# A change to a kernel

A Trainium2 kernel in Tile for eight cores. Each change is traced through the code before it is run; then its result is given, and at the end why.

## The inputs

From the reference program:

~~~python
kernel_name = 'mk_prb_d2_jaxref_r4_9a1ab1'
~~~

The reference program's inputs, by name, type and shape, before any split over the cores:

~~~text
L0_attn_x: bfloat16 [4, 1024, 256]
L0_attn_Wq: bfloat16 [256, 256]
L0_attn_Wk: bfloat16 [256, 256]
L0_attn_Wv: bfloat16 [256, 256]
L0_ffn_Wr: bfloat16 [256, 8]
L0_ffn_br: bfloat16 [8]
L0_ffn_W1: bfloat16 [8, 256, 1024]
L0_ffn_b1: bfloat16 [8, 1024]
L0_ffn_W2: bfloat16 [8, 1024, 256]
L0_ffn_b2: bfloat16 [8, 256]
L1_attn_W_qkv: bfloat16 [256, 768]
L1_attn_W_out: bfloat16 [256, 256]
L1_ffn_W_r: bfloat16 [256, 256]
L1_ffn_W_k: bfloat16 [256, 256]
L1_ffn_W_v: bfloat16 [256, 256]
L1_ffn_mu_r: bfloat16 [256]
L1_ffn_mu_k: bfloat16 [256]
~~~

## The kernel

This version passes the check below.

~~~python
import numpy as np
import ml_dtypes
import concourse.bass as bass
from concourse import mybir
from concourse.kernels.custom_comms.mesh import tile_mesh_allgather_device
from concourse.kernels.custom_comms.operand import get_peer_info
from concourse.libnrt import PhysicalAddress
from concourse.replica_groups import logical_to_physical_core_id
BF = mybir.dt.bfloat16
F32 = mybir.dt.float32
I32 = mybir.dt.int32
U32 = mybir.dt.uint32
OP = mybir.AluOpType
AF = mybir.ActivationFunctionType
AX = mybir.AxisListType
GROUPS = [list(range(8))]
NEG = -1.0e30
C = 192
MC = 128
RC = C - MC
EPS = 1e-5
def input_shard_spec():
    return {"L0_attn_x": (("core_a", "core_b"), None, None)}
def _own_chunk(p, j):
    return 2 * j + ((j + p) & 1)
def _tables():
    bf = ml_dtypes.bfloat16
    P = np.arange(128)
    ident = np.eye(128, dtype=np.float32)
    tri = (P[:, None] < P[None, :]).astype(np.float32)
    ones = np.ones((128, 128), np.float32)
    iota = np.broadcast_to(np.arange(1, C + 1, dtype=np.float32), (128, C))
    hm = (P[:, None] // 16 == np.arange(8)[None, :]).astype(np.float32)
    stat = np.concatenate([ident, tri, ones, iota, hm], axis=1).astype(bf)
    junk = np.zeros((128, 16), np.float32)
    for e in range(8):
        junk[:, 2 * e] = 1025 + e * C + P
        junk[:, 2 * e + 1] = 1025 + (e - 1 + P // RC) * C + MC + P % RC
    i8 = np.broadcast_to(np.arange(8, dtype=np.float32), (128, 8))
    tch = np.broadcast_to(256.0 * np.arange(4, dtype=np.float32), (128, 4))
    statf = np.concatenate([i8, tch, (P + 1.0)[:, None], np.full((128, 1), EPS), junk], axis=1).astype(np.float32)
    diag = np.where(P[None, :] <= P[:, None], 0.0, NEG)
    inv = 1.0 / 500000.0 ** (np.arange(0, 16, 2, dtype=np.float32) / 16)
    masks, fdyn = [], []
    for r in range(8):
        p = r & 1
        mk = []
        for jp in range(2):
            vis = ((jp + p) & 1) == 1
            mk.append(np.concatenate([diag, np.full((128, 128), 0.0 if vis else NEG)], axis=1))
        masks.append(np.concatenate(mk, axis=1))
        ck = []
        for j in range(4):
            t = (_own_chunk(p, j) * 128 + P).astype(np.float32)
            fr = t[:, None] * inv[None, :]
            em = np.concatenate([fr, fr], axis=1)
            ck.append(np.concatenate([np.cos(em), -np.sin(fr), np.sin(fr)], axis=1))
        ck = np.concatenate(ck, axis=1)
        cT, sT = [], []
        for j in range(4):
            t = (_own_chunk(p, j) * 128 + np.arange(128)).astype(np.float32)
            fr = inv[P % 8][:, None] * t[None, :]
            cT.append(np.cos(fr))
            sT.append(np.sin(fr))
        cT = np.concatenate(cT, axis=1)
        sT = np.concatenate(sT, axis=1)
        odd = np.array([(j + p) & 1 for j in range(4)] * 2, np.float32)
        odd = np.broadcast_to(np.concatenate([odd, 1 - odd]), (128, 16))
        fdyn.append(np.concatenate([ck, cT, sT, odd], axis=1))
    return (
        stat,
        statf,
        np.stack(masks).astype(bf),
        np.stack(fdyn).astype(bf),
    )
def kernel(tc, ins, outs):
    nc = tc.nc
    V, S, G, T, SP = nc.vector, nc.scalar, nc.gpsimd, nc.tensor, nc.sync
    out = outs[0]
    stat_n, statf_n, mask_n, fdyn_n = _tables()
    stat_d = nc.inline_tensor(stat_n, name="tab_stat")
    statf_d = nc.inline_tensor(statf_n, name="tab_statf")
    mask_d = nc.inline_tensor(mask_n, name="tab_mask")
    fdyn_d = nc.inline_tensor(fdyn_n, name="tab_fdyn")
    ydst = nc.dram_tensor("ydst", [1025 + 8 * C, 256], BF)
    with tc.sbuf_pool(name="wp", bufs=1) as wp, tc.sbuf_pool(name="rp", bufs=2) as rp, \
            tc.psum_pool(name="pp", bufs=1) as pp:
        def W(shape, dt, name):
            return wp.tile(shape, dt, name=name)
        def PS(shape, dt, tag="mm"):
            return pp.tile(shape, dt, name=tag, tag=tag, bufs=4)
        pid = SP.partition_id()
        par = pid % 2
        stat = W([128, 384 + C + 8], BF, "stat")
        S.dma_start(out=stat[:, 0:128], in_=stat_d[:, 0:128])
        xt = W([128, 2, 2, 2, 256], BF, "xt")
        xv = ins["L0_attn_x"][0, :, :].rearrange("(jj k h r) d -> r jj k h d", jj=2, k=2, h=2)
        def load_x(k, o):
            h = par if (k + o) % 2 == 0 else 1 - par
            SP.dma_start(out=xt[:, :, k, o, :], in_=xv[:, :, k, bass.ds(h, 1), :].rearrange("r jj o d -> r jj (o d)"))
        load_x(0, 0)
        load_x(1, 0)
        load_x(0, 1)
        load_x(1, 1)
        xs = xt[:, :, :, :, :].rearrange("r jj k o d -> r (jj k) o d")
        def load_sq(key, name, n=256, eng=SP):
            t = W([128, 2, n], BF, name)
            eng.dma_start(out=t[:], in_=ins[key][:, :].rearrange("(k p) e -> p k e", p=128))
            return t
        wr = W([128, 2, 8], BF, "wr")
        S.dma_start(out=wr[:], in_=ins["L0_ffn_Wr"][:, :].rearrange("(k p) e -> p k e", p=128))
        S.dma_start(out=stat[:, 128:384 + C + 8], in_=stat_d[:, 128:384 + C + 8])
        statf = W([128, 30], F32, "statf")
        S.dma_start(out=statf[:], in_=statf_d[:, :])
        wq = load_sq("L0_attn_Wq", "wq", eng=S)
        wk = load_sq("L0_attn_Wk", "wk", eng=S)
        br = W([128, 8], BF, "br")
        G.dma_start(out=br[:], in_=ins["L0_ffn_br"][:].rearrange("(o e) -> o e", o=1).to_broadcast([128, 8]))
        b1r = W([64, 128], BF, "b1r")
        G.dma_start(out=b1r[:], in_=ins["L0_ffn_b1"][:, :].rearrange("e (c p) -> (e c) p", p=128))
        mur = W([4, 128], BF, "mur")
        G.dma_start(out=mur[0:2, :], in_=ins["L1_ffn_mu_r"][:].rearrange("(c p) -> c p", p=128))
        G.dma_start(out=mur[2:4, :], in_=ins["L1_ffn_mu_k"][:].rearrange("(c p) -> c p", p=128))
        ident = stat[:, 0:128]
        tri = stat[:, 128:256]
        ones = stat[:, 256:384]
        iota = stat[:, 384:384 + C]
        hm = stat[:, 384 + C:384 + C + 8]
        mask = W([128, 2, 256], BF, "mask")
        SP.dma_start(out=mask[:], in_=mask_d[bass.ds(pid, 1), :, :].rearrange("o p (a k) -> (o p) a k", a=2))
        zero = W([128, 256], BF, "zero")
        G.memset(zero[:], 0.0)
        w1 = [wp.tile([128, 2, 1024], BF, name=f"w1_{e}", tag=f"w1_{e}") for e in range(8)]
        w2 = [W([128, 8, 256], BF, f"w2_{e}") for e in range(8)]
        def load_w(e):
            SP.dma_start(out=w1[e][:], in_=ins["L0_ffn_W1"][e, :, :].rearrange("(k p) h -> p k h", p=128))
            SP.dma_start(out=w2[e][:], in_=ins["L0_ffn_W2"][e, :, :].rearrange("(c p) d -> p c d", p=128))
        load_w(0)
        load_w(1)
        SP.dma_start(out=ydst[1:1025, :].rearrange("(p n) d -> p n d", n=8),
                     in_=zero[:].unsqueeze(1).to_broadcast([128, 8, 256]))
        wv = load_sq("L0_attn_Wv", "wv")
        b2 = W([8, 256], BF, "b2")
        SP.dma_start(out=b2[:], in_=ins["L0_ffn_b2"][:, :])
        for e in range(2, 8):
            load_w(e)
        wqkv = load_sq("L1_attn_W_qkv", "wqkv", 768)
        f_r = load_sq("L1_ffn_W_r", "f_r")
        f_k = load_sq("L1_ffn_W_k", "f_k")
        f_v = load_sq("L1_ffn_W_v", "f_v")
        wo = load_sq("L1_attn_W_out", "wo")
        fdyn = W([128, 128 + 1024 + 16], BF, "fdyn")
        SP.dma_start(out=fdyn[:], in_=fdyn_d[bass.ds(pid, 1), :, :].rearrange("o p k -> (o p) k"))
        ckt = fdyn[:, 0:128].rearrange("p (j t d) -> p j t d", j=4, t=2)
        from_pair = fdyn[:, 1152:1160]
        from_own = fdyn[:, 1160:1168]
        vpid = V.partition_id()
        vpid_load = nc.cur_bb.bb.instructions[-1]
        vpair = vpid // 2 * 2
        vmate = vpair + (1 - vpid % 2)
        ev = [0]
        def evac(o_, i_):
            ev[0] += 1
            if ev[0] % 2:
                V.tensor_copy(o_, i_)
            else:
                S.copy(o_, i_)
        def after(a, b):
            tc.add_manual_dep(a.ins, b.ins.name, mybir.DependencyInfo(mybir.DependencyClass.NoSync, mybir.DependencyReason.DATA),
                              reason="issue order")
        fill = W([128, 512], BF, "fill")
        V.memset(fill[:], 0.0)
        def keep_warm(n, dep=None):
            ps = PS([128, 512], F32)
            for _ in range(n):
                mm = T.matmul(ps[:], lhsT=fill[:, 0:128], rhs=fill[:], start=True, stop=True, skip_group_check=True)
                if dep is not None:
                    after(mm, dep)
        N = {}
        def in_order(names):
            insts = [i for n in names.split() for i in (N[n] if isinstance(N[n], list) else [N[n]])]
            for x, y in zip(insts, insts[1:]):
                after(y, x)
        def M(name, *args, **kw):
            N.setdefault(name, []).append(T.matmul(*args, **kw))
        def MT(name, *args):
            N.setdefault(name, []).append(T.transpose(*args))
        def bc(ap, shape):
            return ap.to_broadcast(shape)
        warm = W([1, 1], F32, "warm")
        G.memset(warm[:], 0.0)
        S.activation(warm[:], warm[:], AF.Exp)
        def rstd_of(var, n, name):
            v = W([128, n], F32, name + "_v")
            y = W([128, n], F32, name + "_y")
            t = W([128, n], F32, name + "_t")
            V.tensor_scalar(v[:], var, EPS, None, op0=OP.add)
            V.tensor_scalar(y[:].bitcast(I32), v[:].bitcast(I32), -0.5, 0x5F376908, op0=OP.mult, op1=OP.add)
            for c0 in (1.5008789, 1.5000006):
                V.tensor_tensor(t[:], y[:], y[:], op=OP.mult)
                V.scalar_tensor_tensor(t[:], t[:], -0.5, v[:], op0=OP.mult, op1=OP.mult)
                V.scalar_tensor_tensor(y[:], t[:], c0, y[:], op0=OP.add, op1=OP.mult)
            return y
        keep_warm(6)
        xTr = W([128, 2, 512], BF, "xTr")
        for k in range(2):
            ps = PS([128, 512], BF)
            for j in (0, 2, 1, 3):
                tr = T.transpose(ps[:, j * 128:(j + 1) * 128], xs[:, j, 0, k * 128:(k + 1) * 128], ident)
            S.copy(xTr[:, k, :], ps[:])
        keep_warm(1, tr)
        st = W([128, 8, 6], F32, "st")
        mv = W([128, 2, 4, 2], F32, "mv")
        xn = W([128, 4, 2, 256], BF, "xn")
        xnT = W([128, 2, 4, 2, 128], BF, "xnT")
        rs0 = [None, None]
        def stats(o):
            for j in (0, 2, 1, 3):
                V.bn_stats(st[:, o * 4 + j, :], xs[:, j, o, :])
                V.bn_aggr(mv[:, o, j, :], st[:, o * 4 + j, :])
            rs0[o] = rstd_of(mv[:, o, :, 1], 4, f"rs0{o}")
        stats(0)
        lg_ps = PS([128, 4, 8], F32)
        for j in range(4):
            for k in range(2):
                T.matmul(lg_ps[:, j, :], lhsT=xTr[:, k, j * 128:(j + 1) * 128], rhs=wr[:, k, :],
                         start=(k == 0), stop=(k == 1))
        sw_ps = PS([128, 8], F32)
        for k in range(2):
            swm = T.matmul(sw_ps[:], lhsT=ones, rhs=wr[:, k, :], start=(k == 0), stop=(k == 1))
        keep_warm(8, swm)
        sw = W([128, 8], F32, "sw")
        S.copy(sw[:], sw_ps[:])
        lg = W([128, 4, 8], F32, "lg")
        lt = W([128, 4, 8], F32, "lt")
        V.tensor_tensor(lt[:], bc(mv[:, 0, :, 0:1], [128, 4, 8]), bc(sw[:].unsqueeze(1), [128, 4, 8]), op=OP.mult)
        V.tensor_tensor(lt[:], lg_ps[:], lt[:], op=OP.subtract)
        V.tensor_tensor(lt[:], lt[:], bc(rs0[0][:].unsqueeze(2), [128, 4, 8]), op=OP.mult)
        V.tensor_tensor(lg[:], lt[:], bc(br[:].unsqueeze(1), [128, 4, 8]), op=OP.add)
        mx = W([128, 4, 8], F32, "mx")
        mi = W([128, 4, 8], U32, "mi")
        for j in range(4):
            V.max(mx[:, j, :], lg[:, j, :])
            V.max_index(mi[:, j, :], mx[:, j, :], lg[:, j, :])
        i8 = statf[:, 0:8]
        m1 = W([128, 4, 8], F32, "m1")
        m2 = W([128, 4, 8], F32, "m2")
        mb = W([128, 4, 8], BF, "mb")
        V.tensor_tensor(m1[:], bc(i8.unsqueeze(1), [128, 4, 8]), bc(mi[:, :, 0:1], [128, 4, 8]), op=OP.is_equal)
        V.tensor_tensor(m2[:], bc(i8.unsqueeze(1), [128, 4, 8]), bc(mi[:, :, 1:2], [128, 4, 8]), op=OP.is_equal)
        V.tensor_tensor(mb[:], m1[:], m2[:], op=OP.add)
        rk_ps = PS([128, 4, 8], F32)
        T.matmul(rk_ps[:], lhsT=tri, rhs=mb[:].rearrange("p j e -> p (j e)"), start=True, stop=False)
        for c in range(3):
            T.matmul(rk_ps[:, c + 1:4, :], lhsT=ones, rhs=bc(mb[:, c:c + 1, :], [128, 3 - c, 8]),
                     start=False, stop=(c == 2))
        R = W([128, 4, 8], F32, "R")
        ranked = V.scalar_tensor_tensor(R[:], rk_ps[:], 1.0, mb[:], op0=OP.add, op1=OP.mult)
        ct_ps = PS([128, 8], F32)
        for c in range(4):
            T.matmul(ct_ps[:], lhsT=ones, rhs=mb[:, c, :], start=(c == 0), stop=(c == 3))
        ctf = W([1, 1], F32, "ctf")
        V.reduce_max(ctf[:], ct_ps[0:1, :], axis=AX.X)
        cti = W([1, 1], I32, "cti")
        V.tensor_copy(cti[:], ctf[:])
        nm = W([128, 8], F32, "nm")
        def normalise(o):
            V.scalar_tensor_tensor(nm[:, 4 * o:4 * o + 4], mv[:, o, :, 0], -1.0, rs0[o][:], op0=OP.mult, op1=OP.mult)
            for j in range(4):
                if j % 2 == o:
                    V.tensor_scalar(xn[:, j, o, :], xs[:, j, o, :], mv[:, o, j, 0:1], rs0[o][:, j:j + 1],
                                    op0=OP.subtract, op1=OP.mult)
                else:
                    S.activation(xn[:, j, o, :], xs[:, j, o, :], AF.Identity, bias=nm[:, 4 * o + j:4 * o + j + 1],
                                 scale=rs0[o][:, j:j + 1])
        def transposed(o):
            for k in range(2):
                ps = PS([128, 4, 128], BF, "at")
                for j in range(4):
                    T.transpose(ps[:, j, :], xn[:, j, o, k * 128:(k + 1) * 128], ident)
                if k == 0:
                    after(V.tensor_copy(xnT[:, k, :, o, :], ps[:]), ranked)
                else:
                    S.copy(xnT[:, k, :, o, :], ps[:])
        normalise(0)
        dl = W([128, 4], F32, "dl")
        V.tensor_tensor(dl[:], mx[:, :, 1], mx[:, :, 0], op=OP.subtract)
        ed = W([128, 4], F32, "ed")
        S.activation(ed[:], dl[:], AF.Exp)
        g1 = W([128, 4], F32, "g1")
        g2 = W([128, 4], F32, "g2")
        V.tensor_scalar(g1[:], ed[:], 1.0, None, op0=OP.add)
        V.reciprocal(g1[:], g1[:])
        V.tensor_tensor(g2[:], ed[:], g1[:], op=OP.mult)
        gt = W([128, 4, 8], F32, "gt")
        gt2 = W([128, 4, 8], F32, "gt2")
        G.tensor_tensor(gt[:], m1[:], bc(g1[:].unsqueeze(2), [128, 4, 8]), op=OP.mult)
        G.tensor_tensor(gt2[:], m2[:], bc(g2[:].unsqueeze(2), [128, 4, 8]), op=OP.mult)
        G.tensor_tensor(gt[:], gt[:], gt2[:], op=OP.add)
        tcol = W([128, 4, 8, 4], BF, "tcol")
        G.tensor_copy(tcol[:, :, :, 0], bc(statf[:, 12:13].unsqueeze(2), [128, 4, 8]))
        V.scalar_tensor_tensor(tcol[:, :, :, 1], m2[:], 128.0, bc(statf[:, 8:12].unsqueeze(2), [128, 4, 8]),
                               op0=OP.mult, op1=OP.add)
        G.tensor_copy(tcol[:, :, :, 2], gt[:])
        G.tensor_tensor(tcol[:, :, :, 3], gt[:], tcol[:, :, :, 2], op=OP.subtract)
        gb = W([128, 4, 8], BF, "gb")
        G.tensor_copy(gb[:], gt[:])
        b1T = W([128, 64], F32, "b1T")
        ps = PS([128, 64], BF)
        T.transpose(ps[:], b1r[:], ident[0:64, 0:64])
        S.copy(b1T[:], ps[:])
        muT = W([128, 4], F32, "muT")
        ps = PS([128, 4], BF)
        T.transpose(ps[:], mur[:], ident[0:4, 0:4])
        S.copy(muT[:], ps[:])
        scat = []
        def scatter(src, dst, h):
            si = G.indirect_dma_start(out=ydst[:, :], out_offset=bass.IndirectOffsetOnAxis(ap=dst[:, h:h + 1], axis=0),
                                      in_=src, in_offset=None)
            for prev in scat:
                tc.declare_no_dep(si.ins, prev.ins, reason="rows are disjoint")
            scat.append(si)
        def one_hot(r):
            oh = rp.tile([128, 4, C], BF, name="oh", bufs=4)
            for c in range(4):
                V.tensor_scalar(oh[:, c, :], iota, r[:, c], None, op0=OP.is_equal)
            return oh
        def slots(e, oh):
            n = 1 + e % 2
            ip = PS([128, n, 4], F32)
            for c in range(4):
                T.matmul(ip[:, 0, :], lhsT=oh[:, c, 0:MC], rhs=tcol[:, c, e, :], start=(c == 0), stop=(c == 3),
                         skip_group_check=True)
            if n == 2:
                for i, (o, x) in enumerate([(ready[e - 1][0], e - 1), (oh, e)]):
                    for c in range(4):
                        T.matmul(ip[i * RC:(i + 1) * RC, 1, :], lhsT=o[:, c, MC:C], rhs=tcol[:, c, x, :],
                                 start=(c == 0), stop=(c == 3), skip_group_check=True)
            info = rp.tile([128, n, 4], F32, name=f"info{n}")
            S.copy(info[:], ip[:])
            dst = None
            if e < 6:
                dj = rp.tile([128, n], F32, name=f"dj{n}")
                V.scalar_tensor_tensor(dj[:], info[:, :, 0], 0.0, statf[:, 14 + 2 * e:14 + 2 * e + n], op0=OP.is_equal, op1=OP.mult)
                da = rp.tile([128, n], F32, name=f"da{n}")
                V.tensor_tensor(da[:], info[:, :, 0], info[:, :, 1], op=OP.add)
                dst = rp.tile([128, n], I32, name=f"dst{n}", bufs=3)
                V.tensor_tensor(dst[:], da[:], dj[:], op=OP.add)
            gs = rp.tile([128, n], F32, name=f"gs{n}", bufs=3)
            V.tensor_tensor(gs[:], info[:, :, 2], info[:, :, 3], op=OP.add)
            return dst, gs
        def dispatch(oh):
            xg = rp.tile([128, 2, C], BF, name="xg", bufs=3)
            xp = PS([128, 2, C], F32)
            for k in range(2):
                for c in range(4):
                    T.matmul(xp[:, k, :], lhsT=xn[:, c, 0, k * 128:(k + 1) * 128], rhs=oh[:, c, :],
                             start=(c == 0), stop=(c == 3))
            V.tensor_copy(xg[:], xp[:])
            return xg
        def hidden(xg, w1e, b1e):
            h_sb = rp.tile([128, 8, C], BF, name="h_sb", bufs=3)
            for hp in range(4):
                hps = PS([128, 2, C], F32)
                for i in range(2):
                    hc = hp * 2 + i
                    for k in range(2):
                        T.matmul(hps[:, i, :], lhsT=w1e[:, k, hc * 128:(hc + 1) * 128], rhs=xg[:, k, :],
                                 start=(k == 0), stop=(k == 1))
                for i in range(2):
                    hc = hp * 2 + i
                    if hp % 2 == 0:
                        S.activation(h_sb[:, hc, :], hps[:, i, :], AF.Relu, bias=b1e[:, hc:hc + 1])
                    else:
                        V.tensor_scalar(h_sb[:, hc, :], hps[:, i, :], b1e[:, hc:hc + 1], 0.0,
                                        op0=OP.add, op1=OP.max)
            return h_sb
        def result(parts, gate, on_act):
            yps = PS([128, 256], F32)
            n = sum(hi - lo for _, _, lo, hi in parts)
            for hc in range(8):
                p = 0
                for h_sb, w2e, lo, hi in parts:
                    T.matmul(yps[p:p + hi - lo, :], lhsT=h_sb[:, hc, lo:hi], rhs=w2e[:, hc, :],
                             start=(hc == 0), stop=(hc == 7), skip_group_check=True)
                    p += hi - lo
            ysb = rp.tile([128, 256], BF, name="ysb", bufs=9)
            if on_act:
                S.activation(ysb[0:n, :], yps[0:n, :], AF.Copy, scale=gate[0:n])
            else:
                V.tensor_scalar(ysb[0:n, :], yps[0:n, :], gate[0:n], None, op0=OP.mult)
            return ysb
        ready, hid, ys = {}, {}, {}
        def prepare(e):
            oh = one_hot(R[:, :, e:e + 1])
            xg = dispatch(oh)
            ready[e] = (oh, *slots(e, oh), xg)
        def run(e):
            oh, dst, gs, xg = ready[e]
            hid[e] = hidden(xg, w1[e], b1T[:, e * 8:e * 8 + 8])
            ys[e] = result([(hid[e], w2[e], 0, MC)], gs[:, 0:1], e % 2)
            if e < 6:
                scatter(ys[e][:], dst, 0)
            if e % 2:
                ys[e, 'rest'] = result([(hid[e - 1], w2[e - 1], MC, C), (hid[e], w2[e], MC, C)], gs[:, 1:2], True)
                if e < 6:
                    scatter(ys[e, 'rest'][:], dst, 1)
        gT = W([8, 512], BF, "gT")
        x2h = []
        def base():
            gT_ps = PS([8, 512], BF, "at")
            for j in range(4):
                T.transpose(gT_ps[:, j * 128:(j + 1) * 128], gb[:, j, :], ident)
            S.copy(gT[:], gT_ps[:])
            for h in range(2):
                x2h.append(PS([128, 2, 256], F32, "at"))
            for j in range(4):
                lhs = [(oT[:, 0, j * 128:(j + 1) * 128], wv[:, 0, :]), (oT[:, 1, j * 128:(j + 1) * 128], wv[:, 1, :]),
                       (gT[:, j * 128:(j + 1) * 128], b2[:]), (ident, xs[:, j, 0, :])]
                for i, (l, r) in enumerate(lhs):
                    T.matmul(x2h[j // 2][:, j % 2, :], lhsT=l, rhs=r, start=(i == 0 and j % 2 == 0), stop=False,
                             skip_group_check=True)
        def x2(j):
            return x2h[j // 2][:, j % 2, :]
        prepare(0)
        prepare(1)
        run(0)
        prepare(2)
        run(1)
        def transpose_w(src, name):
            t = W([128, 2, 256], BF, name)
            for k in range(2):
                ps = PS([128, 256], BF, "at")
                for i in range(2):
                    T.transpose(ps[:, i * 128:(i + 1) * 128], src[:, i, k * 128:(k + 1) * 128], ident)
                S.copy(t[:, k, :], ps[:])
            return t
        stats(1)
        normalise(1)
        transposed(0)
        wqT = transpose_w(wq, "wqT")
        wkT = transpose_w(wk, "wkT")
        A = W([128, 2, 256], BF, "A")
        for i in range(2):
            ps = PS([128, 256], F32, "at")
            for k in range(2):
                T.matmul(ps[:], lhsT=wqT[:, k, i * 128:(i + 1) * 128], rhs=wkT[:, k, :], start=(k == 0), stop=(k == 1))
            S.copy(A[:, i, :], ps[:])
        qa = W([128, 2, 512], BF, "qa")
        for i in range(2):
            ps = PS([128, 512], F32, "at")
            for k in range(2):
                T.matmul(ps[:], lhsT=A[:, k, i * 128:(i + 1) * 128], rhs=xnT[:, k, :, 0, :],
                         start=(k == 0), stop=(k == 1))
            S.copy(qa[:, i, :], ps[:])
        transposed(1)
        pT = W([128, 4, 2, 4, 128], BF, "pT")
        def attend(j):
            nk = 256 * (j + 1)
            tiles = []
            mxs = rp.tile([128, 2], F32, name="mxs")
            for a in range(0, nk, 512):
                n = min(512, nk - a)
                s_ps = PS([128, n], F32, "at")
                for k in range(2):
                    T.matmul(s_ps[:], lhsT=qa[:, k, j * 128:(j + 1) * 128],
                             rhs=xnT[:, k, :, :, :].rearrange("p j o t -> p (j o t)")[:, a:a + n],
                             start=(k == 0), stop=False, skip_group_check=True)
                if a + n == nk:
                    T.matmul(s_ps[:, n - 256:n], lhsT=ident, rhs=mask[:, j & 1, :], start=False, stop=True,
                             skip_group_check=True)
                V.reduce_max(mxs[:, len(tiles):len(tiles) + 1], s_ps[:], axis=AX.X)
                tiles.append((a, n, s_ps))
            nb = rp.tile([128, 1], F32, name="nb")
            if len(tiles) == 2:
                V.tensor_scalar(nb[:], mxs[:, 0:1], mxs[:, 1:2], -0.0625, op0=OP.max, op1=OP.mult)
            else:
                V.tensor_scalar(nb[:], mxs[:, 0:1], -0.0625, None, op0=OP.mult)
            p_sb = rp.tile([128, 1024], BF, name="p_sb")
            sm = rp.tile([128, 2], F32, name="sm")
            for i, (a, n, s_ps) in enumerate(tiles):
                S.activation(p_sb[:, a:a + n], s_ps[:], AF.Exp, bias=nb[:], scale=0.0625, accum_out=sm[:, i:i + 1])
            rc = rp.tile([128, 1], F32, name="rc")
            if len(tiles) == 2:
                V.tensor_tensor(sm[:, 0:1], sm[:, 0:1], sm[:, 1:2], op=OP.add)
            V.reciprocal(rc[:], sm[:, 0:1])
            V.tensor_scalar(p_sb[:, 0:nk], p_sb[:, 0:nk], rc[:], None, op0=OP.mult)
            ps = PS([128, 1024], BF, "at")
            for s in range(2 * (j + 1)):
                T.transpose(ps[:, s * 128:(s + 1) * 128], p_sb[:, s * 128:(s + 1) * 128], ident)
            evac(pT[:, 0:j + 1, :, j, :], ps[:, 0:nk].rearrange("p (a o q) -> p a o q", o=2, q=128))
        oT = W([128, 2, 512], BF, "oT")
        def attend_v():
            for dc in range(2):
                ps = PS([128, 512], F32, "at")
                for s in range(8):
                    j0 = s // 2
                    T.matmul(ps[:, j0 * 128:512], lhsT=xn[:, j0, s % 2, dc * 128:(dc + 1) * 128],
                             rhs=pT[:, j0, s % 2, j0:4, :], start=(s == 0), stop=(s == 7), skip_group_check=True)
                evac(oT[:, dc, :], ps[:])
        attend(0)
        attend(1)
        prepare(3)
        run(2)
        attend(2)
        prepare(4)
        run(3)
        attend(3)
        prepare(5)
        run(4)
        attend_v()
        prepare(6)
        run(5)
        prepare(7)
        oT67 = W([128, 3, 512], BF, "oT67")
        oh6, oh7 = ready[6][0], ready[7][0]
        for i, parts in enumerate([[(oh6, 0, MC)], [(oh7, 0, MC)], [(oh6, MC, C), (oh7, MC, C)]]):
            ps = PS([128, 512], BF, "at")
            for c in range(4):
                p = 0
                for o, lo, hi in parts:
                    T.transpose(ps[p:p + hi - lo, c * 128:(c + 1) * 128], o[:, c, lo:hi], ident)
                    p += hi - lo
            evac(oT67[:, i, :], ps[:])
        base()
        run(6)
        most = nc.values_load(cti[0:1, 0:1], min_val=0, max_val=512)
        wrot = W([128, 2, 512], BF, "wrot")
        src = wqkv[:, :, 0:512].rearrange("p k (h t d) -> p k h t d", t=2, d=8)
        dstv = wrot[:].rearrange("p k (h t d) -> p k h t d", t=2, d=8)
        for k in range(2):
            G.tensor_scalar(dstv[:, k, :, 0, :], src[:, k, :, 1, :], -1.0, None, op0=OP.mult)
            G.tensor_copy(dstv[:, k, :, 1, :], src[:, k, :, 0, :])
        def shift_w(src, m, name):
            a = W([128, 2, 256], BF, name + "a")
            b = W([128, 2, 256], BF, name + "b")
            for k in range(2):
                ps = PS([128, 256], BF, "at")
                for i in range(2):
                    T.transpose(ps[:, i * 128:(i + 1) * 128], src[:, i, k * 128:(k + 1) * 128], ident)
                S.activation(a[:, k, :], ps[:], AF.Copy, scale=muT[:, 2 * m + k:2 * m + k + 1])
                V.tensor_tensor(b[:, k, :], ps[:], a[:, k, :], op=OP.subtract)
            return a, b
        fra, frb = shift_w(f_r, 0, "fr")
        fka, fkb = shift_w(f_k, 1, "fk")
        fvT = W([128, 2, 256], BF, "fvT")
        for k in range(2):
            ps = PS([128, 256], BF, "at")
            for i in range(2):
                T.transpose(ps[:, i * 128:(i + 1) * 128], f_v[:, i, k * 128:(k + 1) * 128], ident)
            S.activation(fvT[:, k, :], ps[:], AF.Copy, scale=0.5)
        yd = [W([128, 4, 256], BF, f"yd{h}") for h in range(2)]
        for h in range(2):
            yl = SP.dma_start(
                out=yd[h][:], in_=ydst[1 + 512 * h:513 + 512 * h, :].rearrange("(n p) d -> p n d", p=128))
            for si in scat:
                tc.add_manual_dep(yl.ins, si.ins.name,
                                  mybir.DependencyInfo(mybir.DependencyClass.Sync, mybir.DependencyReason.DATA),
                                  reason="all rows written")
        run(7)
        for j in range(4):
            for k in range(2):
                T.matmul(x2(j), lhsT=ident, rhs=yd[j // 2][:, 2 * (j % 2) + k, :], start=False, stop=False,
                         skip_group_check=True)
        for i, y in enumerate([ys[6], ys[7], ys[7, 'rest']]):
            for j in range(4):
                lastmm = T.matmul(x2(j), lhsT=oT67[:, i, j * 128:(j + 1) * 128], rhs=y[:], start=False, stop=(i == 2),
                                  skip_group_check=True)
        with tc.If(most > C):
            with tc.For_i(0, 16) as i:
                e = i % 8
                SP.dma_start(out=w1[0][:], in_=ins["L0_ffn_W1"][bass.ds(e, 1), :, :].rearrange("o (k p) h -> p (o k) h", p=128))
                SP.dma_start(out=w2[0][:], in_=ins["L0_ffn_W2"][bass.ds(e, 1), :, :].rearrange("o (c p) d -> p (o c) d", p=128))
                Re = rp.tile([128, 4], F32, name="Re")
                V.tensor_scalar(Re[:], R[:, :, bass.ds(e, 1)].rearrange("p c o -> p (c o)"), -float(C), None, op0=OP.add)
                V.tensor_copy(R[:, :, bass.ds(e, 1)].rearrange("p c o -> p (c o)"), Re[:])
                te = rp.tile([128, 4, 4], BF, name="te")
                V.tensor_copy(te[:], tcol[:, :, bass.ds(e, 1), :].rearrange("p c o f -> p (c o) f"))
                be = rp.tile([128, 8], F32, name="be")
                V.tensor_copy(be[:], b1T[:, bass.ds(e * 8, 8)])
                oh = one_hot(Re[:].unsqueeze(2))
                ohT = rp.tile([128, 2, 512], BF, name="ohT", bufs=1)
                gs = rp.tile([128, 2], F32, name="gsf")
                for i, (lo, hi) in enumerate([(0, MC), (MC, C)]):
                    n = hi - lo
                    ip = PS([128, 4], F32)
                    for c in range(4):
                        T.matmul(ip[0:n, :], lhsT=oh[:, c, lo:hi], rhs=te[:, c, :], start=(c == 0), stop=(c == 3))
                    info = rp.tile([128, 4], F32, name="infof")
                    S.copy(info[0:n, :], ip[0:n, :])
                    V.tensor_tensor(gs[0:n, i:i + 1], info[0:n, 2:3], info[0:n, 3:4], op=OP.add)
                    ps = PS([128, 512], BF)
                    for c in range(4):
                        T.transpose(ps[0:n, c * 128:(c + 1) * 128], oh[:, c, lo:hi], ident)
                    S.copy(ohT[0:n, i, :], ps[0:n, :])
                h_sb = hidden(dispatch(oh), w1[0], be)
                for i, (lo, hi) in enumerate([(0, MC), (MC, C)]):
                    n = hi - lo
                    yw = result([(h_sb, w2[0], lo, hi)], gs[:, i:i + 1], False)
                    for j in range(4):
                        T.matmul(x2(j), lhsT=ohT[0:n, i, j * 128:(j + 1) * 128], rhs=yw[0:n, :], start=False, stop=True,
                                 skip_group_check=True)
        keep_warm(14, lastmm)
        every = [wp.tile([128, 8, 256], BF, name=f"every{j}", tag=f"w1_{j}") for j in range(4)]
        for j in range(4):
            G.memset(every[j][:], 0.0)
        vg = W([128, 4, 2, 129], BF, "vg")
        G.memset(vg[:], 1.0)
        st1 = W([128, 4, 6], F32, "st1")
        mv1 = W([128, 4, 2], F32, "mv1")
        nm1 = W([128, 4], F32, "nm1")
        xm = W([128, 4, 256], BF, "xm")
        xe = W([128, 2, 4, 130], BF, "xe")
        for j in range(4):
            V.bn_stats(st1[:, j, :], x2(j))
        for j in range(4):
            V.bn_aggr(mv1[:, j, :], st1[:, j, :])
        rs1 = rstd_of(mv1[:, :, 1], 4, "rs1")
        V.scalar_tensor_tensor(nm1[:], mv1[:, :, 0], -1.0, rs1[:], op0=OP.mult, op1=OP.mult)
        for h in (1, 0):
            for j in (2 * h, 2 * h + 1):
                if h == 0:
                    V.tensor_scalar(xm[:, j, :], x2(j), mv1[:, j, 0:1], rs1[:, j:j + 1], op0=OP.subtract, op1=OP.mult)
                else:
                    S.activation(xm[:, j, :], x2(j), AF.Identity, bias=nm1[:, j:j + 1], scale=rs1[:, j:j + 1])
        for h in range(2):
            ps = PS([128, 2, 2, 128], BF)
            for i in range(2):
                for k in range(2):
                    xmt = T.transpose(ps[:, k, i, :], xm[:, 2 * h + i, k * 128:(k + 1) * 128], ident)
            if h == 0:
                V.tensor_copy(xe[:, :, 0:2, 2:130], ps[:])
            else:
                S.copy(xe[:, :, 2:4, 2:130], ps[:])
        keep_warm(2, xmt)
        last = W([128, 2, 5], BF, "last")
        G.memset(last[:], 0.0)
        N['last'] = lcp = V.tensor_copy(last[:, :, 1:5], xe[:, :, :, 129])
        tc.add_manual_dep(lcp.ins, vpid_load.name,
                          mybir.DependencyInfo(mybir.DependencyClass.NoSync, mybir.DependencyReason.DATA), reason="issue order")
        lall = W([128, 8, 10], BF, "lall")
        tile_mesh_allgather_device(tc, lall[:], last[:].rearrange("p k j -> p (k j)"), "R p f -> S p R f",
                                   replica_groups=GROUPS)
        prev_own = W([128, 2, 4], BF, "prev_own")
        N['prev_own'] = V.tensor_tensor(prev_own[:], last[:, :, 0:4], from_own.rearrange("p (k j) -> p k j", k=2), op=OP.mult)
        def xtok(k, j):
            return xe[:, k, j, 2:130]
        def xprev(k, j):
            return xe[:, k, j, 1:129]
        kf = W([128, 4, 256], BF, "kf")
        prev_pair = W([128, 2, 4], BF, "prev_pair")
        def shift_column():
            N['prev_pair'] = V.tensor_tensor(prev_pair[:], lall[:, bass.ds(vmate, 1), :].rearrange("p o (k j) -> p (o k) j", k=2)[:, :, 1:5],
                                             from_pair.rearrange("p (k j) -> p k j", k=2), op=OP.mult)
            N['xcol'] = V.tensor_tensor(xe[:, :, :, 1], prev_pair[:], prev_own[:], op=OP.add)
        kc = W([128, 4, 256], BF, "kc")
        kb = W([128, 2, 4, 256], BF, "kb")
        ks = W([128, 4, 256], BF, "ks")
        ke = W([128, 4, 256], BF, "ke")
        def heads(ap):
            return ap.rearrange("p j (h d) -> p j h d", d=16)
        for j in range(4):
            kp = PS([128, 512], F32)
            for k in range(2):
                M(f'kp{j}', kp[:], lhsT=xtok(k, j), rhs=wqkv[:, k, 256:768], start=(k == 0), stop=(k == 1))
            N[f'kc{j}'] = S.copy(kc[:, j, :], kp[:, 0:256])
            N[f'vg{j}'] = S.copy(vg[:, j, :, 0:128], kp[:, 256:512].rearrange("p (g v) -> p g v", g=2))
        for i in range(2):
            js = slice(2 * i, 2 * i + 2)
            cs = ckt[:, js, :, :].unsqueeze(3).to_broadcast([128, 2, 2, 16, 16])
            N[f'A{i}'] = (G if i else V).tensor_tensor(heads(kb[:, 0, js, :]), heads(kc[:, js, :]), cs[:, :, 0], op=OP.mult)
            for t in range(2):
                N[f'B{t}{i}'] = V.tensor_tensor(heads(kb[:, 1, js, :])[:, :, :, 8 * t:8 * t + 8],
                                                heads(kc[:, js, :])[:, :, :, 8 - 8 * t:16 - 8 * t],
                                                cs[:, :, 1, :, 8 * t:8 * t + 8], op=OP.mult)
        for i in range(2):
            js = slice(2 * i, 2 * i + 2)
            N[f'ks{i}'] = V.tensor_tensor(ks[:, js, :], kb[:, 0, js, :], kb[:, 1, js, :], op=OP.add)
            N[f'ke{i}'] = V.tensor_scalar(ke[:, js, :], ks[:, js, :], 0.0, None, op0=OP.min)
            N[f'ex{i}'] = S.activation(ke[:, js, :], ke[:, js, :], AF.Exp)
            N[f'kf{i}'] = V.scalar_tensor_tensor(kf[:, js, :], ks[:, js, :], 0.0, ke[:, js, :], op0=OP.max, op1=OP.add)
            if i == 0:
                shift_column()
        qf = W([128, 2, 512], BF, "qf")
        qb = [rp.tile([128, 2, 512], BF, name="qb") for g in range(2)]
        t1, t3, t4, t5 = [[W([128, 512], BF, f"{n}_{g}") for g in range(2)] for n in ("t1", "t3", "t4", "t5")]
        for g in range(2):
            for t, w in enumerate((wqkv, wrot)):
                qp = PS([128, 4, 128], F32)
                for k in range(2):
                    M(f'qp{g}{t}', qp[:], lhsT=w[:, k, g * 128:(g + 1) * 128], rhs=xe[:, k, :, 2:130], start=(k == 0), stop=(k == 1))
                N[f'qc{g}{t}'] = S.copy(qb[g][:, t, :], qp[:].rearrange("p j t -> p (j t)"))
            N[f'qb{g}'] = (V if g else G).tensor_tensor(qb[g][:], qb[g][:], fdyn[:, 128:1152].rearrange("p (t n) -> p t n", t=2), op=OP.mult)
            N[f't1{g}'] = V.tensor_tensor(t1[g][:], qb[g][:, 0, :], qb[g][:, 1, :], op=OP.add)
            N[f't3{g}'] = V.tensor_scalar(t3[g][:], t1[g][:], 0.0, None, op0=OP.min)
            N[f't4{g}'] = S.activation(t4[g][:], t3[g][:], AF.Exp, scale=0.25)
            if g == 0:
                N['t50'] = S.activation(t5[g][:], t1[g][:], AF.Relu, scale=0.25)
            else:
                N['t51'] = V.tensor_scalar(t5[g][:], t1[g][:], 0.0, 0.25, op0=OP.max, op1=OP.mult)
            N[f'qf{g}'] = V.tensor_tensor(qf[:, g, :], t5[g][:], t4[g][:], op=OP.add)
        kact = W([128, 2, 512], BF, "kact")
        def mix(i):
            ps = PS([128, 4, 128], F32, "at")
            for n, (w, c) in enumerate([(fka, 2), (fkb, 1)]):
                for k in range(2):
                    M(f'F{i}', ps[:], lhsT=w[:, k, i * 128:(i + 1) * 128], rhs=xe[:, k, :, c:c + 128],
                      start=(n == 0 and k == 0), stop=(n == 1 and k == 1))
            kr = rp.tile([128, 512], BF, name="kr")
            N[f'kr{i}'] = S.activation(kr[:], ps[:].rearrange("p j t -> p (j t)"), AF.Relu)
            N[f'kact{i}'] = G.tensor_tensor(kact[:, i, :], kr[:], kr[:], op=OP.mult)
        mix(0)
        mix(1)
        kv = PS([128, 2, 129], F32, "at")
        for j in range(4):
            for g in range(2):
                M(f'kv{j}', kv[:, g, :], lhsT=kf[:, j, g * 128:(g + 1) * 128], rhs=vg[:, j, g, :],
                  start=(j == 0 and g == 0), stop=(j == 3), skip_group_check=True)
        kvc = W([128, 2, 17], F32, "kvc")
        km = W([128, 2, 8, 16], F32, "km")
        hm2 = hm.unsqueeze(1).unsqueeze(3).to_broadcast([128, 2, 8, 16])
        N['km'] = V.tensor_tensor(km[:], kv[:, :, 0:128].rearrange("p g (h v) -> p g h v", h=8), hm2, op=OP.mult)
        N['kvl'] = V.tensor_copy(kvc[:, :, 16:17], kv[:, :, 128:129])
        N['kvc'] = V.reduce_sum(kvc[:, :, 0:16], km[:].rearrange("p g h v -> p g v h"), axis=AX.X)
        kall = W([128, 8, 34], F32, "kall")
        tile_mesh_allgather_device(tc, kall[:], kvc[:].rearrange("p g f -> p (g f)"), "R p f -> S p R f",
                                   replica_groups=GROUPS)
        th = W([128, 4, 256], F32, "th")
        u = W([128, 4, 256], BF, "u")
        for j in range(4):
            ps = PS([128, 256], F32)
            for k in range(2):
                M(f'g{j}', ps[:], lhsT=xtok(k, j), rhs=fra[:, k, :], start=(k == 0), stop=False)
            for k in range(2):
                M(f'g{j}', ps[:], lhsT=xprev(k, j), rhs=frb[:, k, :], start=False, stop=(k == 1))
            N[f'th{j}'] = S.activation(th[:, j, :], ps[:], AF.Tanh, scale=0.5)
        def gated(j):
            vp = PS([128, 256], F32)
            for k in range(2):
                M(f'w{j}', vp[:], lhsT=kact[:, k, j * 128:(j + 1) * 128], rhs=fvT[:, k, :], start=(k == 0), stop=(k == 1))
            N[f'u{j}'] = V.scalar_tensor_tensor(u[:, j, :], th[:, j, :], 1.0, vp[:], op0=OP.add, op1=OP.mult)
            M(f'ua{j}', x2(j), lhsT=ident, rhs=u[:, j, :], start=False, stop=False, skip_group_check=True)
        gated(0)
        gated(1)
        def idle(name, n):
            ps = PS([128, 512], F32, "at")
            for _ in range(n):
                M(name, ps[:], lhsT=fill[:, 0:128], rhs=fill[:], start=True, stop=True, skip_group_check=True)
        idle('dA', 4)
        kvs = W([128, 2, 17], F32, "kvs")
        N['kvs'] = V.tensor_tensor(kvs[:].rearrange("p g f -> p (g f)"), kall[:, bass.ds(vpair, 1), :].rearrange("p o f -> p (o f)"),
                                   kall[:, bass.ds(vpair + 1, 1), :].rearrange("p o f -> p (o f)"), op=OP.add)
        KV = W([128, 2, 8, 16], BF, "KV")
        KD = W([128, 2, 8], BF, "KD")
        N['KD'] = V.tensor_tensor(KD[:], hm.unsqueeze(1).to_broadcast([128, 2, 8]), kvs[:, :, 16:17].to_broadcast([128, 2, 8]), op=OP.mult)
        for g in range(2):
            N[f'KV{g}'] = V.tensor_tensor(KV[:, g], kvs[:, g, 0:16].unsqueeze(1).to_broadcast([128, 8, 16]),
                                          hm.unsqueeze(2).to_broadcast([128, 8, 16]), op=OP.mult)
        den = PS([128, 4, 2, 8], F32, "at")
        for j in range(4):
            for g in range(2):
                M('den', den[:, j, g, :], lhsT=qf[:, g, j * 128:(j + 1) * 128], rhs=KD[:, g, :], start=True, stop=True,
                  skip_group_check=True)
        dn = W([128, 4, 2, 8], F32, "dn")
        N['dn'] = V.tensor_scalar(dn[:], den[:], 1e-6, None, op0=OP.max)
        for j in range(4):
            N[f'rc{j}'] = V.reciprocal(dn[:, j], dn[:, j])
        fin = [every[j][:, 0, :] for j in range(4)]
        ao = W([128, 4, 256], BF, "ao")
        aoT = W([128, 4, 256], BF, "aoT")
        num = []
        def numerator(j):
            num.append(PS([128, 256], F32))
            for g in range(2):
                M(f'num{j}', num[j][:, g * 128:(g + 1) * 128], lhsT=qf[:, g, j * 128:(j + 1) * 128],
                  rhs=KV[:, g].rearrange("p h v -> p (h v)"), start=True, stop=True, skip_group_check=True)
        numerator(0)
        numerator(1)
        idle('dB', 3)
        gated(2)
        gated(3)
        numerator(2)
        numerator(3)
        for j in range(4):
            N[f'ao{j}'] = V.tensor_tensor(ao[:, j, :].rearrange("p (g h v) -> p g h v", g=2, h=8),
                                          num[j][:].rearrange("p (g h v) -> p g h v", g=2, h=8),
                                          dn[:, j].unsqueeze(3).to_broadcast([128, 2, 8, 16]), op=OP.mult)
            ps = PS([128, 256], BF, "at")
            for k in range(2):
                MT(f'at{j}', ps[:, k * 128:(k + 1) * 128], ao[:, j, k * 128:(k + 1) * 128], ident)
            N[f'aoT{j}'] = S.copy(aoT[:, j, :], ps[:])
            for k in range(2):
                M(f'o{j}', x2(j), lhsT=aoT[:, j, k * 128:(k + 1) * 128], rhs=wo[:, k, :], start=False, stop=(k == 1),
                  skip_group_check=True)
            N[f'fin{j}'] = S.copy(fin[j], x2(j))
        in_order("last prev_own A0 B00 B10 B01 ks0 B11 ke0 prev_pair ks1 xcol ke1 kf0 kf1 t10 t30 km kvl kvc qb1 t11 t31 t51 "
                 "qf0 u0 kvs KD KV0 KV1 qf1 u1 dn rc0 ao0 rc1 ao1 u2 rc2 ao2 u3 rc3 ao3")
        in_order("kc0 kc1 vg0 kc2 vg1 kc3 vg2 vg3 qc00 qc01 ex0 ex1 qc10 kr0 qc11 kr1 th0 t40 th1 t50 t41 th2 th3 "
                 "aoT0 fin0 aoT1 fin1 aoT2 fin2 aoT3 fin3")
        in_order("kp0 kp1 kp2 kp3 qp00 qp01 qp10 qp11 F0 F1 kv0 kv1 kv2 kv3 g0 g1 g2 g3 w0 w1 dA den num0 num1 "
                 "ua0 ua1 dB at0 w2 at1 o0 w3 num2 ua2 o1 at2 num3 ua3 o2 at3 o3")
        def peer(arm, src_rank, dst_rank):
            base = arm.logical - arm.logical % 8
            a, b = [PhysicalAddress.from_phys(logical_to_physical_core_id(base + r, arm.node_id_4), node_id=arm.node_id_4)
                    for r in (src_rank, dst_rank)]
            info = get_peer_info(a, b)
            return info.peer_pid, info.peer_routing_id, info.peer_dma_mask
        with tc.collective(replica_groups=GROUPS, sems=4, shared_outs=[every[j][:, 1:8, :] for j in range(4)]) as cc:
            for arm in tc.SwitchCoreId([mybir.EngineType.Pool, mybir.EngineType.SP], n=256):
                rank = arm.logical % 8
                if rank == 0:
                    cc.wait_entry_barrier(synchronizes=[every[0][:, 1:8, :]])
                for j in range(4):
                    if rank == 0:
                        total = sum(peer(arm, q, 0)[2].bit_count() for q in range(1, 8))
                        cc.wait_inc(cc.sems[j], total, acquire=[every[j][:, 1:8, :]])
                        ev4 = every[j][:].rearrange("p (b q) d -> p q b d", q=2)
                        for q in range(2):
                            c0 = _own_chunk(q, j) * 128
                            SP.dma_start(out=out[:, c0:c0 + 128, :].rearrange("b p d -> p b d"), in_=ev4[:, q, :, :])
                    else:
                        pnc, rid, engines = peer(arm, rank, 0)
                        cc.remote_dma(every[j][:, rank, :], fin[j], remote_sem=cc.sems[j], pid=pnc, routing_id=rid,
                                      dma_engine_mask=engines)
~~~

## The check

Each version is built for the chip and then run in the instruction-level simulator with its race detector on. The run must end, and the outputs must be finite and agree with the reference within bounds. A version can fail by a data race, a semaphore race, a deadlock, NaN or inf, wrong values, a read of memory that it has not written, or a refusal by the build. The simulator fills memory that was never written with NaN and refuses most reads of bytes that still belong to an earlier tile. Tile gives a tile its slot at its first write; tiles of one tag take their slots in the order in which the code first writes them, while other ready work may be reordered; a deadlock over slots is found when the kernel is built.

## Change 1, to the kernel above

~~~diff
--- before.py
+++ after.py
@@ -694,17 +694,14 @@
             N[f't1{g}'] = V.tensor_tensor(t1[g][:], qb[g][:, 0, :], qb[g][:, 1, :], op=OP.add)
             N[f't3{g}'] = V.tensor_scalar(t3[g][:], t1[g][:], 0.0, None, op0=OP.min)
             N[f't4{g}'] = S.activation(t4[g][:], t3[g][:], AF.Exp, scale=0.25)
-            if g == 0:
-                N['t50'] = S.activation(t5[g][:], t1[g][:], AF.Relu, scale=0.25)
-            else:
-                N['t51'] = V.tensor_scalar(t5[g][:], t1[g][:], 0.0, 0.25, op0=OP.max, op1=OP.mult)
+            N[f't5{g}'] = V.tensor_scalar(t5[g][:], t1[g][:], 0.0, 0.25, op0=OP.max, op1=OP.mult)
             N[f'qf{g}'] = V.tensor_tensor(qf[:, g, :], t5[g][:], t4[g][:], op=OP.add)
         kact = W([128, 2, 512], BF, "kact")
         def mix(i):
             ps = PS([128, 4, 128], F32, "at")
             for n, (w, c) in enumerate([(fka, 2), (fkb, 1)]):
                 for k in range(2):
-                    M(f'F{i}', ps[:], lhsT=w[:, k, i * 128:(i + 1) * 128], rhs=xe[:, k, :, c:c + 128],
+                    M(f'F{i}{"ab"[n]}', ps[:], lhsT=w[:, k, i * 128:(i + 1) * 128], rhs=xe[:, k, :, c:c + 128],
                       start=(n == 0 and k == 0), stop=(n == 1 and k == 1))
             kr = rp.tile([128, 512], BF, name="kr")
             N[f'kr{i}'] = S.activation(kr[:], ps[:].rearrange("p j t -> p (j t)"), AF.Relu)
@@ -793,12 +790,12 @@
                 M(f'o{j}', x2(j), lhsT=aoT[:, j, k * 128:(k + 1) * 128], rhs=wo[:, k, :], start=False, stop=(k == 1),
                   skip_group_check=True)
             N[f'fin{j}'] = S.copy(fin[j], x2(j))
-        in_order("last prev_own A0 B00 B10 B01 ks0 B11 ke0 prev_pair ks1 xcol ke1 kf0 kf1 t10 t30 km kvl kvc qb1 t11 t31 t51 "
-                 "qf0 u0 kvs KD KV0 KV1 qf1 u1 dn rc0 ao0 rc1 ao1 u2 rc2 ao2 u3 rc3 ao3")
-        in_order("kc0 kc1 vg0 kc2 vg1 kc3 vg2 vg3 qc00 qc01 ex0 ex1 qc10 kr0 qc11 kr1 th0 t40 th1 t50 t41 th2 th3 "
+        in_order("last prev_own A0 B00 B10 B01 ks0 B11 ke0 prev_pair ks1 xcol ke1 kf0 kf1 t10 km kvl t30 kvc qb1 t50 t11 qf0 t31 t51 "
+                 "kvs KD KV0 KV1 qf1 u0 dn rc0 ao0 u1 rc1 ao1 u2 rc2 ao2 u3 rc3 ao3")
+        in_order("kc0 kc1 vg0 kc2 vg1 kc3 vg2 vg3 qc00 qc01 ex0 ex1 qc10 kr0 qc11 kr1 th0 t40 t41 th1 th2 th3 "
                  "aoT0 fin0 aoT1 fin1 aoT2 fin2 aoT3 fin3")
-        in_order("kp0 kp1 kp2 kp3 qp00 qp01 qp10 qp11 F0 F1 kv0 kv1 kv2 kv3 g0 g1 g2 g3 w0 w1 dA den num0 num1 "
-                 "ua0 ua1 dB at0 w2 at1 o0 w3 num2 ua2 o1 at2 num3 ua3 o2 at3 o3")
+        in_order("kp0 kp1 kp2 kp3 qp00 qp01 qp10 qp11 F0a F0b F1a kv0 kv1 kv2 kv3 F1b g0 g1 g2 g3 w0 w1 dA den num0 num1 "
+                 "ua0 dB at0 w2 o0 ua1 at1 w3 num2 ua2 o1 at2 num3 ua3 o2 at3 o3")
         def peer(arm, src_rank, dst_rank):
             base = arm.logical - arm.logical % 8
             a, b = [PhysicalAddress.from_phys(logical_to_physical_core_id(base + r, arm.node_id_4), node_id=arm.node_id_4)
~~~

### Trace

1. The hunks, in order.
 - Hunk 1a: `t5[0]` moves from ScalarE Relu to the VectorE `tensor_scalar` that `t5[1]` already used; bf16 [128, 512] in SBUF.
 - Hunk 1b: the names `F{i}` split into `F{i}a` and `F{i}b`; tile `ps`, tag "at".
 - Hunk 2, V list: `t30`, `kvc`, `t50`, `qf0`, `u0` and `u1` move.
 - Hunk 2, S list: `t50` leaves, and `t41` comes before `th1`.
 - Hunk 2, PE list: `F1b` goes after `kv3`; `ua1` moves from before `dB` to after `o0`; `o0` moves ahead of `at1`. PSUM tags "mm" and "at", and the banks of `x2h`.

2. `t50` arithmetic. `Relu(0.25*x)` becomes `max(x,0)*0.25`, the same value. Its input `t1[0]` is written by `t10`, earlier in the V list, and `qf0` reads `t5[0]` after `t50`. All operands are SBUF at partition 0. The key `N['t50']` still exists and appears once, in the V list; the S list no longer names it. Closed.

3. Names. `"ab"[n]` gives `F0a F0b F1a F1b`, two matmuls each (k = 0, 1). All four are in the PE list, and none is left as `F0`. `start` falls in `a` at k=0 and `stop` in `b` at k=1, so each group keeps its order. Closed.

4. Does interleaving `kv` inside F1's open group clear its bits? F1 and `kv` are separate live PSUM tiles, and each pads to a bank. The Trainium skill's PSUM page says that a `first_mm` clears only the bank holding its own output, so F1a's partial sum survives.

5. Slots of tag "at" (4). The two `x2h` tiles stay live until `fin3`, which leaves two slots. First writes in code order: F0, F1, kv, dA, den, dB, at0 to at3. New PE order: F0a, F1a, kv0, dA, den, dB, at0, at1, at2, at3, the same.
 - F0 and F1 hold the two slots, so `kv0` needs F0's release, which is `kr0`.
 - `kr0` needs F0b and, on S, `qc10` before it; both are independent of kv.
 - dA needs F1's slot: `kr1` after F1b, and F1b precedes dA.
 - den needs kv's slot: `km` and `kvl`, which need kv3.
 - dB takes dA's slot; at0 needs `dn`, which needs den; at1 takes dB's; at2 needs aoT0; at3 needs aoT1.
 No cycle over these slots.

6. Slots of tag "mm" (4). The round is g0 g1 g2 g3, then w0 w1 num0 num1, then w2 w3 num2 num3.
 - w0, w1, num0 and num1 need th0 to th3.
 - w2 needs `u0`, which is before `dn` in V.
 - w3 needs `ao0`: V has `ao0 u1 rc1 ao1`, and PE puts w3 after at1, which needs ao1.
 - num2 needs u1 and num3 needs ao1.
 Code order of first writes (gated 0,1; num 0,1; gated 2,3; num 2,3) matches the PE list. Closed.

7. S and V cross-waits at the start.
 - S: `kr1 th0 t40 t41 th1`. t40 needs t30, which follows `kvl`; kvl needs kv3; kv3 needs kr0, earlier on S.
 - t41 needs t31, and V places t31 after `qf0`, which needs t40. t40 precedes t41 on S, so this resolves.
 - th0 needs g0, after F1b; F1b needs `xcol`, which precedes `kf0` on V.
 - th1 waits for t41, which no longer needs anything from th1 onward. Then w1 needs th1's slot, and nothing before t41 needs w1.
 No cycle.

8. The middle of V: `t51 kvs KD KV0 KV1 qf1 u0 dn`. `kvs` waits for the second gather, whose input `kvc` is earlier on V. `den` needs KD, qf0 and qf1, all before `dn`. `u0` needs w0, which is before dA on PE. `num0` needs KV0, KV1 and both halves of `qf`, also earlier. Closed.

9. The tail of PE: `ua0 dB at0 w2 o0 ua1 at1 w3`. at0 needs ao0, whose predecessors on V (`u0 dn rc0`) depend on nothing after at0. o0 needs aoT0, after th3 on S. ua1 needs u1, directly after ao0. By data alone the chain runs.

10. Can `o0` precede `ua1` on PE? The targets are `x2(0)` and `x2(1)`, and `x2h[j // 2][:, j % 2, :]` puts both in `x2h[0]`. Its shape [128, 2, 256] in F32 is 2048 bytes per partition, exactly one bank. Both are TensorE writes to that bank, at columns 0-255 and 256-511.
 Trace order: `gated(1)` creates `ua1`, and the later `for j` loop creates `o0`. So the code writes ua1 first and o0 second, while the new list adds edges from o0 to ua1.

11. Does Tile hold an edge between them? Its tracking for PSUM works by bank: within one tensor, accesses to one bank count as overlapping even at disjoint columns. A pair on two engines is serialised, and a pair on TensorE gets queue order. Read as an order-only edge in trace order, that makes `o0` wait for `ua1`. The line `in_order("... w2 o0 ua1 at1 ...")` makes `ua1` wait for `o0` through `after(y, x)`. The two edges form a cycle, and neither instruction can be scheduled.

12. Does the passing order show that such a swap is allowed? In the old list `x2h[0]` sees ua0, ua1, o0, o1 and `x2h[1]` sees ua2, ua3, o2, o3. ua3 is before o2 in both lists. Each sequence equals its trace order, so no same-bank TensorE pair was inverted before. In the new list only ua1 and o0 are inverted.
 If queue order instead means just whatever order is emitted, no edge exists and the swap is harmless: columns are disjoint, all `start=False`, and the bits were set in `base()`.

13. The S reader. `fin0` reads `x2(0)`, traced after ua1 and o0, and waits for both at bank level. o1 is traced after fin0 and waits for it. ua1 depends on u1, which needs no fin0, so this part alone resolves. No unordered bank access by PE and S appears.

14. Weighing. Values, slots and the interleaved F1 group hold. The one inversion against trace order is o0 before ua1 in one bank. With bank-level tracking that includes an order edge for a TensorE pair, the scheduler meets a cycle when the kernel is built. The remaining doubt is whether that edge is recorded for disjoint columns on one engine. Forecast: the build finds a deadlock between `o0` and `ua1`.

Verdict before the run: it deadlocks (chance of passing: 36 in 100).

### Result

The version deadlocked.

~~~text
concourse.bass_interp.DeadlockException: Deadlock detected!
Core 0, ins I-1709, InstMatmult from kernel.py::185 deadlocked waiting for instruction I-1771, InstMatmult from kernel.py::185 to start in instruction I-1709
Core 0, ins I-1736, InstReciprocal from kernel.py::764 deadlocked waiting for instruction I-1757, InstTensorScalarPtr from kernel.py::738 to start in instruction I-1736
Core 0, ins I-1753, InstMatmult from kernel.py::185 deadlocked waiting for instruction I-1761, InstMatmult from kernel.py::185 to start in instruction I-1753
Core 0, ins I-1755, InstMatmult from kernel.py::185 deadlocked waiting for instruction I-1776, InstMatmult from kernel.py::187 to start in instruction I-1755
Core 0, ins I-1757, InstTensorScalarPtr from kernel.py::738 deadlocked waiting for instruction I-1756, InstMatmult from kernel.py::185 to complete in instruction I-1757
Core 0, ins I-1757, InstTensorScalarPtr from kernel.py::738 deadlocked waiting for instruction I-1781, InstTensorTensor from kernel.py::782 to start in instruction I-1757
Core 0, ins I-1758, InstMatmult from kernel.py::185 deadlocked waiting for instruction I-1757, InstTensorScalarPtr from kernel.py::738 to complete in instruction I-1758
Core 0, ins I-1758, InstMatmult from kernel.py::185 deadlocked waiting for instruc
~~~

## Trying a fix

Step 11 found it. By trace order I-1709 is likely `ua1` and I-1771 the second matmul of `o0`; `w3` (I-1755) waits behind at `at1` (I-1776). The message is cut before the line for `o0`. The repair must list `ua1` before `o0`.

~~~diff
--- before.py
+++ after.py
@@ -796,5 +796,5 @@
                  "aoT0 fin0 aoT1 fin1 aoT2 fin2 aoT3 fin3")
         in_order("kp0 kp1 kp2 kp3 qp00 qp01 qp10 qp11 F0a F0b F1a kv0 kv1 kv2 kv3 F1b g0 g1 g2 g3 w0 w1 dA den num0 num1 "
-                 "ua0 dB at0 w2 o0 ua1 at1 w3 num2 ua2 o1 at2 num3 ua3 o2 at3 o3")
+                 "ua0 dB at0 w2 ua1 o0 at1 w3 num2 ua2 o1 at2 num3 ua3 o2 at3 o3")
         def peer(arm, src_rank, dst_rank):
             base = arm.logical - arm.logical % 8
~~~

Both matmul groups into `x2h[0]` now follow trace order. `ua1` needs `u1`, which needs `ao0` and `w1`, and neither waits for `o0` or `at1`. `o0` then needs only `aoT0`, and the order of first writes under both PSUM tags is unchanged. The risk is a second cycle in the tail, behind `o0`, that the first one hid; the chain through `w3`, `num2`, `o1` and `at2` shows none, so a pass is likely. Chance of passing: 93 in 100.

The patched version passed the check.

The run confirms that `ua1` before `o0` cures the fault for the check, and that no second cycle lay behind it; the patched version was not run on a chip. Only `o0` issued ahead of `ua1` is given up. The names given to the message's numbers rest on a count. The forecast's "`o0` then needs only `aoT0`" leaves out `wo`, which is loaded long before. No run tested the other moves alone.

## Why change 1 failed

Queue order between two TensorE writes to one PSUM bank of one tile follows the order in which the code emits them, even at disjoint columns. A manual edge may choose among orders that agree with it, but not reverse it. The rule comes from Tile's bank tracking. Before the change the list had `ua0 ua1` ahead of `o0` and `o1`, so its edges for `x2h[0]` pointed the same way as the traced ones. The printed message shows the wait on one side of the pair; the opposite wait follows from the code and from the one swap that passed.

On a chip. The build stops while the instructions are being ordered, so no program exists and nothing reaches a chip.

The trace in hindsight. Steps 10 and 11 decided it, and both hold. One detail of step 1 is false, without effect on the verdict: `kvc` does not move in the V list, since it still follows `kvl` and `t30` and precedes `qb1`; it is `t30` that moves past `km` and `kvl`. One detail of step 5 is false too, also without effect: only `x2h[1]` stays live until `fin3`, since the last use of `x2h[0]` is `fin1`. The doubt left in steps 12 and 14, whether an edge is kept for disjoint columns on one engine, is settled by the patched version, in which one swap was enough: it is kept. Step 11's reading of that edge was an inference until then.

To carry over. When a manual issue-order list is rearranged, compare each pair of TensorE writes into one PSUM bank with the order in which the code emits them, even at disjoint columns. A manual edge against that order, between writes into one bank of one tile, closes a cycle.
